# A change to a kernel

A Trainium2 kernel in raw Bass. Each change is traced through the code before it is run; then its result is given, and at the end why.

## The inputs

From the reference program:

~~~python
kernel_name = 'mk_xattn_seq_d2_seqx_r4_78b9ad'
~~~

The reference program's inputs, by name, type and shape:

~~~text
x: float32 [16, 128, 512]
ctx_2048: float32 [16, 128, 512]
L0_xattn_ln1_w: float32 [512]
L0_xattn_ln1_b: float32 [512]
L0_xattn_ln2_w: float32 [512]
L0_xattn_ln2_b: float32 [512]
L0_xattn_maa_x: float32 [512]
L0_xattn_maa_w1: float32 [512, 160]
L0_xattn_maa_w2: float32 [5, 32, 512]
L0_xattn_maa_stack: float32 [5, 512]
L0_xattn_time_decay: float32 [512]
L0_xattn_decay_w1: float32 [512, 64]
L0_xattn_decay_w2: float32 [64, 512]
L0_xattn_faaaa: float32 [32, 16]
L0_xattn_Wr: float32 [512, 512]
L0_xattn_Wk: float32 [512, 512]
L0_xattn_Wv: float32 [512, 512]
L0_xattn_Wg: float32 [512, 512]
L0_xattn_Wo: float32 [512, 512]
L0_xattn_gn_w: float32 [512]
L0_xattn_gn_b: float32 [512]
L0_xattn_ffn_maa_k: float32 [512]
L0_xattn_ffn_maa_r: float32 [512]
L0_xattn_ffn_Wk: float32 [512, 512]
L0_xattn_ffn_Wr: float32 [512, 512]
L0_xattn_ffn_Wv: float32 [512, 512]
L1_xattn_ln1_scale: float32 [512]
L1_xattn_ln1_offset: float32 [512]
L1_xattn_wq1: float32 [512, 2048]
L1_xattn_bq1: float32 [2048]
L1_xattn_wk1: float32 [512, 2048]
L1_xattn_bk1: float32 [2048]
L1_xattn_wv1: float32 [512, 2048]
L1_xattn_bv1: float32 [2048]
L1_xattn_wo1: float32 [2048, 512]
L1_xattn_bo1: float32 [512]
L1_xattn_bias_k1: float32 [1, 1, 16, 128]
L1_xattn_bias_v1: float32 [1, 1, 16, 128]
L1_xattn_ln2_scale: float32 [512]
L1_xattn_ln2_offset: float32 [512]
L1_xattn_wq2: float32 [512, 2048]
L1_xattn_bq2: float32 [2048]
L1_xattn_wk2: float32 [512, 2048]
L1_xattn_bk2: float32 [2048]
L1_xattn_wv2: float32 [512, 2048]
L1_xattn_bv2: float32 [2048]
L1_xattn_wo2: float32 [2048, 512]
L1_xattn_bo2: float32 [512]
L1_xattn_bias_k2: float32 [1, 1, 16, 128]
L1_xattn_bias_v2: float32 [1, 1, 16, 128]
L1_xattn_ln_mlp_scale: float32 [512]
L1_xattn_ln_mlp_offset: float32 [512]
L1_xattn_w_fc1: float32 [512, 2048]
L1_xattn_b_fc1: float32 [2048]
L1_xattn_w_fc2: float32 [2048, 512]
L1_xattn_b_fc2: float32 [512]
~~~

## The kernel

This version passes the check below. Parts that the changes do not touch are left out, as marked.

~~~python
import math
from contextlib import ExitStack
import numpy as np
import concourse.bass as bass
from concourse import mybir
ALU = mybir.AluOpType
ACT = mybir.ActivationFunctionType
AX = mybir.AxisListType.X
F32 = mybir.dt.float32
FR = mybir.dt.float32r
P = 128
B, L, E = 16, 128, 512
EC = E // P
NQ = B // 4
QT = 4 * L
HS = 16
EPS = 1e-5
NH, KD = 16, 128
F = 2048
SCALE = float(KD) ** -0.5
LORA = 32
# ... lines 22 to 24 left out
VEC = {n: i * EC for i, n in enumerate(VEC_NAMES)}
NV = len(VEC_NAMES) * EC
class Steps:
    def __init__(self, engine, sem, base=0):
        self.engine, self.sem, self.base, self.n = engine, sem, base, 0
    def link(self, instruction):
        self.n += 1
        instruction.then_inc(self.sem, 1)
        self.engine.wait_ge(self.sem, self.base + self.n)
# ... lines 34 to 37 left out
def layernorm_stats(v, x4, stats, mv, rstd, bn_done, stats_ready, n, steps=4):
# ... lines 39 to 43 left out
        ins = v.bn_aggr(mv[:, b, :], stats[:, b, :])
    ins.then_inc(stats_ready, 1)
def layernorm_dve(v, x4, xn4, stats, mv, std, rstd, bn_done, stats_ready, std_ready, xn0_ready, n, link):
    layernorm_stats(v, x4, stats, mv, rstd, bn_done, stats_ready, n)
    v.wait_ge(std_ready, n + 1)
    link(v.reciprocal(rstd[:, :], std[:, :]))
    for b in range(4):
        v.tensor_scalar(xn4[:, b, :], x4[:, b, :], mv[:, b, 0:1], rstd[:, b:b + 1], ALU.subtract,
                        ALU.mult).then_inc(xn0_ready, 1)
def time_mix(nc, io, x2, common):
    MIX = [None, 1, 2, 0, 3, 4]
    STEPS = 32
    with ExitStack() as ctx:
        def sb(n, s, d=F32):
            return ctx.enter_context(nc.sbuf_tensor("tm_" + n, s, d))
# ... lines 59 to 63 left out
        def ps(n, s):
            return ctx.enter_context(nc.psum_tensor("tm_" + n, s, F32))
        def sem(n):
            return ctx.enter_context(nc.semaphore("tm_" + n))
        vec, ident, eps, xq, xres, raw = [common[n] for n in ("vec", "ident", "eps", "xq", "xres", "raw")]
# ... lines 69 to 85 left out
        stats = sb("stats", [P, 4, 6])
        mv = sb("mv", [P, 4, 2])
        std = sb("std", [P, 4])
        rstd = sb("rstd", [P, 4])
# ... lines 90 to 112 left out
        first_in, const_in = sem("first_in"), sem("const_in")
        wv_in, wkr_in, spread_in, late_in = sem("wv_in"), sem("wkr_in"), sem("spread_in"), sem("late_in")
        w_hi_ready, w_ready = sem("w_hi_ready"), sem("w_ready")
        x_in = [sem("x_in%d" % b) for b in range(2)]
        s0_in, res_in, res_added = sem("s0_in"), sem("res_in"), sem("res_added")
        x2_out, cm_first_in = common["x2_out"], common["cm_first_in"]
        ready, pad_ready = sem("ready"), sem("pad_ready")
        ln_step, stats_ready, std_ready, xn0_ready = sem("ln_step"), sem("stats_ready"), sem("std_ready"), sem("xn0_ready")
        xnT_full, xn_ready, sx_ready = sem("xnT_full"), sem("xn_ready"), sem("sx_ready")
# ... lines 122 to 149 left out
        FIRST = (("vec", vec), ("ident", ident), ("prev1", prev), ("lora1", lora1), ("dec1", dec1))
        N_FIRST = 16 * len(FIRST)
# ... lines 152 to 156 left out
        def _(sp):
            def load_x(q, b):
                sp.dma_start(xq[:, b, :], io["x"][bass.ds(q * 4 + b, 1)].rearrange("a t e -> (a t) e")).then_inc(x_in[b // 3], 16)
            for b in range(4):
                load_x(0, b)
            for name, tile in FIRST:
                sp.dma_start(tile[:], io[name]).then_inc(first_in, 16)
            sp.dma_start(wv[:], io["l0w"][0]).then_inc(wv_in, 16)
            sp.dma_start(raw_lora2, io["lora2r"][:, 0:4, :]).then_inc(spread_in, 16)
            sp.dma_start(raw_lora2_last, io["lora2r"][:, 4:5, :]).then_inc(spread_in, 16)
            for name, tile in CONSTS:
                sp.dma_start(tile[:], io[name]).then_inc(const_in, 16)
            def store(q):
                sp.wait_ge(res_added, q * 4 + 4)
                sp.dma_start(x2[bass.ds(q * 4, 4)].rearrange("b t e -> t b e"), xres[:]).then_inc(x2_out, 16)
            def load_rows(q):
                sp.wait_ge(xn0_ready, q * 4)
# ... lines 174 to 185 left out
            for q in range(NQ):
                sp.wait_ge(x2_out, q * 16 + 16)
                sp.dma_start(xres[:], io["x"][bass.ds(q * 4, 4)].rearrange("b t e -> t b e")).then_inc(res_in, 16)
                if q < NQ - 2:
                    load_rows(q + 2)
                if q < NQ - 1:
# ... lines 192 to 198 stand in the diff
                sp.dma_start((wv, wk, wr)[w], io["l0w"][5 + w]).then_inc(cm_first_in, 16)
            store(NQ - 1)
        @block.gpsimd
        def _(gp):
            gp.memset(eps[:], EPS).then_inc(ready, 1)
# ... lines 204 to 209 left out
            def receptance_key(q, f):
# ... lines 211 to 218 left out
                gp.tensor_tensor(quad3(h5[:]), quad3(rr[:, f, :]), kk[:, f, :, 1:L + 1], ALU.mult).then_inc(rk_ready, 1)
            def value_lo(q, c):
                gp.wait_ge(v_hi_ready, q * 3 + c)
                gp.tensor_tensor(quad3(v_lo[:, c % 2, :]), vv[:, c, :, 0:L], quad3(v_hi[:, c % 2, :]), ALU.subtract).then_inc(v_split_ready, 1)
            def bonus(q, f):
# ... lines 224 to 226 left out
                gp.tensor_tensor(quad3(bb[:, f % 2, :]), quad3(ew[:]), vv[:, f, :, 1:L + 1], ALU.mult).then_inc(bonus_used, 1)
            def gate_mix(q, c):
                gp.wait_ge(xg_mixed, q * 4 + (c + 1))
                gp.tensor_tensor(xg[:, c, :], xg[:, c, :], sx[:, c, :], ALU.mult).then_inc(xg_ready, 1)
                gp.wait_ge(xg_ready, q * 8 + (2 * c + 1))
                gp.tensor_tensor(quad3(xg[:, c, :]), quad3(xg[:, c, :]), xn[:, c, :, 1:L + 1], ALU.add).then_inc(xg_ready, 1)
            def add_bonus(q, f):
                gp.wait_ge(att_ready, q * 4 + (f + 1))
                gp.wait_ge(bonus_used, q * 8 + (f * 2 + 2 if f < 3 else 6))
                gp.tensor_tensor(h5[:], h5[:], bb[:, f % 2, :], ALU.add).then_inc(bonus_used, 1)
            gp.wait_ge(w_ready, 1)
            gp.memset(wd[:], 0.0).then_inc(ready, 1)
# ... lines 239 to 274 left out
        def _(act):
            def roots(q):
                act.wait_ge(stats_ready, q + 1)
                act.activation(std[:, :], mv[:, :, 1], ACT.Sqrt, bias=eps[:]).then_inc(std_ready, 1)
            def norm_apply(q, b):
                if b == 0:
                    act.wait_ge(ln_step, q * 6 + 6)
                act.activation(xa[:, b, :], xq[:, b, :], ACT.Identity, bias=shiftb[:, b:b + 1],
                               scale=rstd[:, b:b + 1]).then_inc(xn0_ready, 1)
            def normalised(q, c):
                act.wait_ge(xnT_full, q * 4 + (c + 1))
                act.activation(xn[:, c, :, 1:L + 1], quad3(xnT[c]), ACT.Identity,
                               bias=vec[:, VEC["ln1_b"] + c:VEC["ln1_b"] + c + 1],
# ... lines 288 to 319 left out
            def body(q, first, last=False):
# ... lines 321 to 372 left out
                if first:
                    act.wait_ge(const_in, N_CONST)
# ... lines 375 to 377 left out
                for t in range(STEPS):
# ... lines 379 to 383 left out
                    for f in range(EC):
# ... lines 385 to 401 left out
                        if not last and t == (20, 22, 24, 28)[f]:
                            norm_apply(q + 1, f)
                    if not last and t == 15:
                        roots(q + 1)
            def joint(q):
# ... lines 407 to 410 left out
                attended(q, 3)
                square(q, 3)
                deviation(q, 3)
# ... lines 414 to 419 stand in the diff
            roots(0)
            for b in range(4):
                norm_apply(0, b)
            act.wait_ge(first_in, N_FIRST)
# ... lines 424 to 428 left out
            with act.Fori(1, NQ - 1) as q:
                body(q, False)
                joint(q)
            body(NQ - 1, False, True)
            closing(NQ - 1)
        @block.vector
        def _(v):
            def norm_stats(q, b):
                if b == 0:
                    v.wait_ge(x_in[0], q * 48 + 48)
                elif b == 3:
                    v.wait_ge(x_in[1], q * 16 + 16)
                v.bn_stats(stats[:, b, :], xq[:, b, :]).then_inc(ln_step, 1)
            def norm_gather(q):
                v.wait_ge(ln_step, q * 6 + 4)
                v.memset(rstd[:, :], 1.0)
                for b in range(4):
                    ins = v.bn_aggr(mv[:, b, :], stats[:, b, :])
                ins.then_inc(stats_ready, 1)
            def norm_scale(q):
                v.wait_ge(std_ready, q + 1)
                v.reciprocal(rstd[:, :], std[:, :]).then_inc(ln_step, 1)
            def norm_shift(q):
                v.wait_ge(ln_step, q * 6 + 5)
                v.scalar_tensor_tensor(out=shiftb[:, :], in0=mv[:, :, 0], scalar=-1.0, in1=rstd[:, :],
                                       op0=ALU.mult, op1=ALU.mult).then_inc(ln_step, 1)
            def shift(q):
# ... lines 456 to 459 left out
                for c in range(EC):
                    v.wait_ge(xn_ready, q * 4 + (c + 1))
                    v.tensor_tensor(quad3(sx[:, c, :]), xn[:, c, :, 0:L], xn[:, c, :, 1:L + 1], ALU.subtract).then_inc(sx_ready, 1)
# ... lines 463 to 489 left out
            def gated(q, f):
# ... lines 491 to 493 left out
                b_ = VEC["gn_b"] + f
# ... lines 495 to 503 left out
            def body(q, first, last=False):
# ... lines 505 to 513 left out
                for t in range(STEPS):
# ... lines 515 to 520 left out
                    v.tensor_tensor(pair4, pair4, kk[:, g:g + 1, :, 0:L].broadcast_to([P, 2, 4, L]), ALU.mult).then_inc(scanned, 1)
# ... lines 522 to 524 left out
                    for d in range(2):
                        v.tensor_tensor_scan(state[t % 2][:, d, :], wd[:, g].rearrange("p b t -> p (b t)"), pair[:, d, :], 0.0,
                                             ALU.mult, ALU.add).then_inc(scanned, 1)
# ... lines 528 to 536 left out
            def joint(q):
                more = q + 2 < NQ
                if more:
                    norm_stats(q + 2, 0)
                    norm_stats(q + 2, 1)
# ... lines 542 to 545 left out
                if more:
                    norm_stats(q + 2, 2)
                    norm_stats(q + 2, 3)
                    norm_gather(q + 2)
# ... lines 550 to 554 left out
                    mix(q + 1, 1, c)
                mixes(q + 1, 2)
                for c in range(EC):
# ... lines 558 to 565 stand in the diff
            v.memset(std[:], 1.0)
            for b in range(4):
                norm_stats(0, b)
            norm_gather(0)
            norm_scale(0)
            norm_shift(0)
            v.wait_ge(first_in, N_FIRST)
            shift(0)
            v.wait_ge(const_in, N_CONST)
            for f in range(EC):
                u = VEC["faaaa"] + f
                v.tensor_scalar(head_sum_u[:, f, :], head_sum[:], vec[:, u:u + 1], None, ALU.mult)
# ... lines 578 to 580 left out
            v.tensor_tensor(lora2p[32:64, 0:4, :], raw_lora2[32:64], lora2p[32:64, 0:4, :], ALU.subtract)
            v.tensor_tensor(lora2p[32:64, 4:5, :], raw_lora2_last[32:64], lora2p[32:64, 4:5, :], ALU.subtract).then_inc(w_ready, 1)
# ... lines 583 to 587 left out
            for q in range(1, NQ - 1):
# ... lines 589 to 593 left out
        def _(pe):
# ... lines 595 to 603 left out
            def transposes(q, c):
                pe.wait_ge(xn0_ready, q * 4 + 4)
# ... lines 606 to 608 left out
            def lora(q, k, c):
                pe.wait_ge(xf_ready, q * 20 + (c + 1))
                rows = (P, LORA)[k]
# ... lines 612 to 885 left out
            pe.wait_ge(first_in, N_FIRST)
# ... lines 887 to 894 left out
def channel_mix(nc, io, x2, x3, common, early):
    with ExitStack() as ctx:
        def sb(n, s, d=F32):
            return ctx.enter_context(nc.sbuf_tensor("cm_" + n, s, d))
        def ps(n, s):
            return ctx.enter_context(nc.psum_tensor("cm_" + n, s, F32))
        def sem(n):
            return ctx.enter_context(nc.semaphore("cm_" + n))
        vec, ident, eps, prev, xq, xres = [common[n] for n in ("vec", "ident", "eps", "prev0", "xq", "xres")]
        gate, relu, gy = [common["raw"][:, j * EC:(j + 1) * EC, :] for j in range(3)]
# ... lines 905 to 907 left out
        stats = sb("stats", [P, 4, 6])
        mv = sb("mv", [P, 4, 2])
        std = sb("std", [P, 4])
        rstd = sb("rstd", [P, 4])
        lnx = sb("lnx", [P, 4, E])
# ... lines 913 to 916 left out
        x_lo = [sb("xk_lo", [P, EC, QT], FR), sb("xr_lo", [P, EC, QT], FR)]
        k2_hi = sb("k2_hi", [P, EC, QT], FR)
        k2_lo = sb("k2_lo", [P, EC, QT], FR)
# ... lines 920 to 926 stand in the diff
        ln_step, xnT_full, xn_ready, prev_ready = sem("ln_step"), sem("xnT_full"), sem("xn_ready"), sem("prev_ready")
        sx_ready, xf_ready, hi_ready, split_ready = sem("sx_ready"), sem("xf_ready"), sem("hi_ready"), sem("split_ready")
        k_full, r_full, y_full, relu_ready = sem("k_full"), sem("r_full"), sem("y_full"), sem("relu_ready")
# ... lines 930 to 933 left out
        @block.sync
        def _(sp):
# ... lines 936 to 946 stand in the diff
                    sp.dma_start(early["sv"][:], io["wv"][0]).then_inc(early["wv_in"], 16)
                    sp.dma_start(early["hv"][:], io["head_vec"]).then_inc(early["const_in"], 16)
# ... lines 949 to 955 stand in the diff
        def _(gp):
            gp.memset(rest[:], 0.0).then_inc(x3_out, 16)
        @block.scalar
        def _(act):
            def split_w(j):
                act.wait_ge(first_in, N_FIRST)
                act.activation(w_hi[:, j], raw[j][:], ACT.Copy).then_inc(w_hi_ready, 1)
            def roots(q):
                act.wait_ge(stats_ready, q + 1)
                act.activation(std[:, :], mv[:, :, 1], ACT.Sqrt, bias=eps[:]).then_inc(std_ready, 1)
            def normalised(q):
                act.wait_ge(xnT_full, q + 1)
                for c in range(EC):
                    act.activation(xn[:, c, :, 1:L + 1], tr[:, c, :].rearrange("p (b t) -> p b t", b=4), ACT.Identity,
                                   bias=vec[:, VEC["ln2_b"] + c:VEC["ln2_b"] + c + 1],
                                   scale=vec[:, VEC["ln2_w"] + c:VEC["ln2_w"] + c + 1]).then_inc(xn_ready, 1)
# ... lines 972 to 982 left out
            def gates(q):
                for b in range(4):
# ... lines 985 to 991 stand in the diff
            mix_hi(0, 1)
# ... lines 993 to 999 stand in the diff
                mix_hi(q + 1, 0)
# ... lines 1001 to 1006 stand in the diff
                v.wait_ge(w_hi_ready, j + 1)
                v.tensor_tensor(w_lo[:, j], raw[j][:], w_hi[:, j], ALU.subtract).then_inc(w_ready, 1)
            def link(q):
                def step(ins):
# ... lines 1011 to 1022 stand in the diff
                for c in range(EC):
                    v.wait_ge(xn_ready, q * 4 + (c + 1))
                    v.tensor_tensor(sx[:, c, :].rearrange("p (b t) -> p b t", b=4), xn[:, c, :, 0:L],
                                    xn[:, c, :, 1:L + 1], ALU.subtract).then_inc(sx_ready, 1)
            def mix(q, j, name):
                for c in range(EC):
                    v.wait_ge(sx_ready, q * 4 + (c + 1))
                    m = VEC[name] + c
                    v.scalar_tensor_tensor(out=xf[j][:, c, :].rearrange("p (b t) -> p b t", b=4),
                                           in0=sx[:, c, :].rearrange("p (b t) -> p b t", b=4), scalar=vec[:, m:m + 1],
                                           in1=xn[:, c, :, 1:L + 1], op0=ALU.mult, op1=ALU.add).then_inc(xf_ready, 1)
                for c in range(EC):
                    v.wait_ge(hi_ready, q * 8 + (4 * j + c + 1))
                    v.tensor_tensor(x_lo[j][:, c, :], xf[j][:, c, :], x_hi[j][:, c, :], ALU.subtract).then_inc(split_ready, 1)
            def first_mix():
                v.tensor_copy(xn[:, :, :, 0], prev[:, :, 0:4]).then_inc(prev_ready, 1)
                v.wait_ge(prev_ready, 1)
                for c in range(EC + 1):
                    if c < EC:
                        v.wait_ge(xn_ready, c + 1)
                        v.tensor_tensor(sx[:, c, :].rearrange("p (b t) -> p b t", b=4), xn[:, c, :, 0:L],
                                        xn[:, c, :, 1:L + 1], ALU.subtract).then_inc(sx_ready, 1)
                        v.wait_ge(sx_ready, c + 1)
                        m = VEC["ffn_maa_k"] + c
                        v.scalar_tensor_tensor(out=xf[0][:, c, :].rearrange("p (b t) -> p b t", b=4),
                                               in0=sx[:, c, :].rearrange("p (b t) -> p b t", b=4), scalar=vec[:, m:m + 1],
                                               in1=xn[:, c, :, 1:L + 1], op0=ALU.mult, op1=ALU.add).then_inc(xf_ready, 1)
                    if c > 0:
                        v.wait_ge(hi_ready, c)
                        v.tensor_tensor(x_lo[0][:, c - 1, :], xf[0][:, c - 1, :], x_hi[0][:, c - 1, :], ALU.subtract).then_inc(split_ready, 1)
            def square(q):
                for c in range(EC):
                    v.wait_ge(relu_ready, q * 4 + (c + 1))
                    v.tensor_tensor(xf[0][:, c, :], relu[:, c, :], relu[:, c, :], ALU.mult).then_inc(k2_ready, 1)
                for c in range(EC):
                    v.wait_ge(k2_hi_ready, q * 4 + (c + 1))
                    v.tensor_tensor(k2_lo[:, c, :], xf[0][:, c, :], k2_hi[:, c, :], ALU.subtract).then_inc(k2_split_ready, 1)
            def add(q):
                v.wait_ge(res_in, q * 16 + 16)
                for b in range(4):
                    v.wait_ge(gate_ready, q * 4 + (b + 1))
                    v.wait_ge(y_full, q * 4 + (b + 1))
                    v.tensor_tensor(gy[:, b, :], gate[:, b, :], mm[:, b, :], ALU.mult).then_inc(gated, 1)
# ... lines 1066 to 1072 stand in the diff
            mix(0, 1, "ffn_maa_r")
# ... lines 1074 to 1080 stand in the diff
                mix(q + 1, 0, "ffn_maa_k")
# ... lines 1082 to 1095 stand in the diff
                    if read is not None:
                        pe.wait_ge(gated, read + (f + 1))
                    for c in range(EC):
# ... lines 1099 to 1102 left out
            def receptances(q):
                for b in range(4):
                    for c in range(EC):
                        pe.wait_ge(split_ready, q * 8 + (4 + c + 1))
                        ins = mm3(pe, tr[:, b, :], (x_hi[1][:, c, b * P:(b + 1) * P], x_lo[1][:, c, b * P:(b + 1) * P]),
                                  (w_hi[:, 1, c, :], w_lo[:, 1, c, :]), c == 0, c == EC - 1)
                    ins.then_inc(r_full, 1)
            def values(q):
                for b in range(4):
                    for c in range(EC):
                        pe.wait_ge(k2_split_ready, q * 4 + (c + 1 if b == 0 else 4))
# ... lines 1114 to 1120 stand in the diff
                pe.wait_ge(split_ready, c + 1)
                for f in range(EC):
                    ins = mm3(pe, mm[:, f, :], (w_hi[:, 0, c, f * P:(f + 1) * P], w_lo[:, 0, c, f * P:(f + 1) * P]),
                              (x_hi[0][:, c, :], x_lo[0][:, c, :]), c == 0, c == EC - 1)
                    if c == EC - 1:
                        ins.then_inc(k_full, 1)
            with pe.Fori(0, NQ - 1) as q:
# ... lines 1128 to 1134 stand in the diff
            receptances(NQ - 1)
            values(NQ - 1)
def cross_attend(nc, io, x3, out, common, early):
    HT = 8
    G = NH // 2
    KW = L + 1
    BANK_Q, BANK_K, BANK_O, BANK_SC = 0, 1, 2, 5
    CTX_BANKS = (7, 4)
# ... lines 1143 to 1149 stand in the diff
        def sb(n, s, d=F32):
            return ctx.enter_context(nc.sbuf_tensor("ca_" + n, s, d))
        def two(n, s):
            return (sb(n + "_hi", s, FR), sb(n + "_lo", s, FR))
        def sem(n):
            return ctx.enter_context(nc.semaphore("ca_" + n))
# ... lines 1156 to 1161 left out
        vec, ident, eps = common["vec"], common["ident"], common["eps"]
        at = common["at"]
        hv, sk, sv, bvr = early["hv"], early["sk"], early["sv"], early["bvr"]
# ... lines 1165 to 1167 left out
        xres = [common["raw"][:, 0:HT, :], early["ctx"]]
        lt = common["raw"][:, HT:HT + 4, :]
        stats = sb("stats", [P, 4, 6])
        mv = sb("mv", [P, 4, 2])
        std = sb("std", [P, 4])
        rstd = sb("rstd", [P, 4])
# ... lines 1174 to 1189 left out
        qT = [common["xres"][:, i, :] for i in range(2)]
        kT = [sb("k%d" % i, [P, 4, KW]) for i in range(2)]
        vT = [common["xq"][:, 2 * i:2 * i + 2, :].rearrange("p a (b m) -> p (a b) m", b=2) for i in range(2)]
        pr = sb("pr", [P, 4, KW])
        pT = [common["xres"][:, 2 + i, :] for i in range(2)]
# ... lines 1195 to 1197 left out
        uT = [[alias("u%d_%s" % (i, part), [P, QT], at[n] + (4096, 6144)[k], FR) for k, part in enumerate(("hi", "lo"))]
              for i, n in enumerate(("xq", "xres"))]
# ... lines 1200 to 1204 left out
        ps = ctx.enter_context(nc.psum_tensor("ca_ps", [P, 8, QT], F32))
        const_in, dv_in, wk_in, wv_in, c_in = [early[n] for n in ("const_in", "dv_in", "wk_in", "wv_in", "c_in")]
        x3_out = common["x3_out"]
        bo_in, dv_ready = sem("bo_in"), sem("dv_ready")
        x_in = [sem("x_in%d" % quad) for quad in range(2)]
        out_done = [sem("out_done%d" % quad) for quad in range(2)]
        c_hi, c_split = sem("c_hi"), sem("c_split")
# ... lines 1212 to 1218 stand in the diff
        q_full, k_full, v_full, o_full = sem("q_full"), sem("k_full"), sem("v_full"), sem("o_full")
        q_out, k_out, v_out, o_out, kcol = sem("q_out"), sem("k_out"), sem("v_out"), sem("o_out"), sem("kcol")
        sc_full, softmax_step, exp_done = sem("sc_full"), sem("softmax_step"), sem("exp_done")
# ... lines 1222 to 1228 left out
        class Unit:
            def __init__(self, h, st, g, quad):
                self.h, self.st, self.g, self.quad = h, st, g, quad
                self.n = g * 2 + ((h * 2 + st) * 16 + quad)
                self.wq = g + (h * 24 + st * 8)
                self.wkv = g + (h * 16 + st * 8)
                self.o = g * 2 + (h * 48 + st * 16 + quad)
                self.ln = (h * 3 + st) * 2 + quad
                self.stage = h * 2 + st
# ... lines 1238 to 1291 left out
        def _(sp):
# ... lines 1293 to 1326 left out
            for h in range(2):
                for i in range(16):
# ... lines 1329 to 1334 left out
                    if more:
# ... lines 1336 to 1338 left out
                        sp.dma_start(bvr[:], io["bvb"][(kv + 1) % 16]).then_inc(dv_in, 16)
# ... lines 1340 to 1343 left out
                    sp.dma_start(sk[:], io["wk"][(kv + 1) % 16]).then_inc(wk_in, 16)
# ... lines 1345 to 1373 left out
        def _(gp):
            def value_bias(i):
                gp.wait_ge(dv_in, 16 * (i + 1))
                if i > 0:
                    gp.wait_ge(v_out, i * 4)
                gp.tensor_tensor(dv[:], bvr[:, 0, :], bvr[:, 1, :], ALU.subtract).then_inc(dv_ready, 1)
# ... lines 1380 to 1385 stand in the diff
            def weight_sums(C):
                i, n = C.wq, C.ws * 10
                a11, a12 = sq[:, 0:2, 0:P], sq[:, 2:4, 0:P]
                a21, a22 = sq[:, 0:2, P:2 * P], sq[:, 2:4, P:2 * P]
                gp.wait_ge(wq_in, 16 * (i + 1))
                gp.tensor_tensor(ws_raw[:, 0], a21, a22, ALU.add).then_inc(ws_step, 1)
                gp.tensor_tensor(ws[0][:, 0], a21, a22, ALU.add).then_inc(ws_step, 1)
                gp.wait_ge(ws_step, n + 1)
                gp.tensor_tensor(ws_raw[:, 1], ws_raw[:, 0], a11, ALU.subtract).then_inc(ws_step, 1)
                gp.tensor_tensor(ws[0][:, 1], ws_raw[:, 0], a11, ALU.subtract).then_inc(ws_step, 1)
                gp.wait_ge(ws_step, n + 3)
                gp.tensor_tensor(ws_raw[:, 2], a12, ws_raw[:, 1], ALU.subtract).then_inc(ws_step, 1)
                gp.tensor_tensor(ws[0][:, 2], a12, ws_raw[:, 1], ALU.subtract).then_inc(ws_step, 1)
                gp.wait_ge(ws_step, n + 6)
                gp.tensor_tensor(ws[1][:], ws_raw[:], ws[0][:], ALU.subtract).then_inc(ws_step, 1)
            def weight_sum_in_place(C):
                a11, a21 = sq[:, 0:2, 0:P], sq[:, 0:2, P:2 * P]
                hi, lo, raw = [t[:, 0:2, P:2 * P] for t in (wq[0], wq[1], wq_raw)]
                gp.tensor_tensor(raw, a11, a21, ALU.subtract).then_inc(ws_step, 1)
                gp.tensor_tensor(hi, a11, a21, ALU.subtract).then_inc(ws_step, 1)
                gp.wait_ge(ws_step, C.ws * 10 + 9)
                gp.tensor_tensor(lo, raw, hi, ALU.subtract).then_inc(ws_step, 1)
# ... lines 1408 to 1434 left out
        def _(act):
# ... lines 1436 to 1441 left out
            def p1_out(C, out, bank):
                act.wait_ge(fast_full, C.fast * 7 + 1)
                act.activation(out, ps[:, bank, 0:HALF], ACT.Copy).then_inc(p1_read, 1)
# ... lines 1445 to 1447 left out
            def query_out(C, hd, bank):
                act.wait_ge(q_full, C.plain + (hd + 1))
                wait_apart(act)
                act.activation(qT[hd][:], ps[:, bank, :], ACT.Identity, bias=head_col(C, "bq", hd)).then_inc(q_out, 1)
            def rows_hi(C):
# ... lines 1453 to 1455 left out
                act.wait_ge(t_raw, C.rows * 4 + 2)
                act.activation(t12[C.h][0][:, C.quad], t12_raw[C.h][:, C.quad], ACT.Copy).then_inc(t_hi, 1)
                act.wait_ge(t_raw, C.rows * 4 + 3)
                act.activation(t4[0][:, C.quad], t4_raw[:, C.quad], ACT.Copy).then_inc(t_hi, 1)
                act.wait_ge(t_raw, C.rows * 4 + 4)
                act.activation(h2[0][:, 0:2, at:at + HALF], third(C), ACT.Copy).then_inc(t_hi, 1)
            def key_out(C, hd):
                act.wait_ge(k_full, C.n * 2 + (hd + 1))
                wait_apart(act)
                act.activation(kT[hd][:, :, 0:L].rearrange("p b (j s) -> p b s j", s=TB), ps[:, BANK_K, :].rearrange("p (b s j) -> p b s j", b=4, j=4), ACT.Identity,
                               bias=head_col(C, "bk", hd)).then_inc(k_out, 1)
            def exps(A, hd):
                act.wait_ge(softmax_step, A.n * 10 + (5 * hd + 2))
                for b in range(4):
                    o = (b % 2) * KW
                    ins = act.activation(pr[:, b, :], ps[:, BANK_SC + b // 2, o:o + KW], ACT.Exp,
                                         bias=nbs[hd][:, b:b + 1], scale=SCALE, accum_out=sms[hd][:, b:b + 1])
                ins.then_inc(exp_done, 1)
            def context_hi(A, hd):
                act.wait_ge(pv_full, A.n * 2 + (hd + 1))
# ... lines 1476 to 1488 stand in the diff
                        act.wait_ge(lh_dve, ln * 2 + (c + 1))
                    else:
                        act.wait_ge(lh_act, ln * 2 + (c - 1))
                    act.activation(h2[0][:, c, quad * QT:(quad + 1) * QT], lt[:, c, :], ACT.Copy).then_inc(h_hi, 1)
# ... lines 1493 to 1496 left out
            def first():
                C = Unit(0, 0, 0, 0)
                split_one(wk, sk, wk_in, wk_hi, 0)
                act.wait_ge(c_in[0], 16)
# ... lines 1501 to 1514 stand in the diff
                exps(A, 0)
                key_out(C, 0)
# ... lines 1517 to 1519 left out
                roots(C.ln)
                split_one(wk, sk, wk_in, wk_hi, C.wkv + 1)
                context_hi(A, 0)
                context_hi(A, 1)
                norm_hi(C.ln, C.st, 1)
# ... lines 1525 to 1528 left out
            def plain_slot(A, C):
                exps(A, 0)
                query_out(C, 0, BANK_Q)
                if C.quad == 0:
                    split_one(wv, sv, wv_in, wv_hi, C.wkv)
# ... lines 1534 to 1597 left out
            def gelus(M, k):
# ... lines 1599 to 1602 left out
                act.activation(gelu[:, k, :], ps[:, M.banks[k], :], ACT.Gelu,
                               bias=hv[:, bass.ds(M.g * 2 + (10 * NH + k), 1)]).then_inc(gelu_step, 1)
# ... lines 1605 to 1636 left out
        def _(v):
# ... lines 1638 to 1691 left out
            def rows_lo(C):
# ... lines 1693 to 1695 left out
                v.wait_ge(t_hi, C.rows * 3 + 2)
                v.tensor_tensor(t4[1][:, C.quad], t4_raw[:, C.quad], t4[0][:, C.quad], ALU.subtract).then_inc(t_split, 1)
                v.wait_ge(t_hi, C.rows * 3 + 3)
                v.tensor_tensor(h2[1][:, 0:2, at:at + HALF], third(C), h2[0][:, 0:2, at:at + HALF], ALU.subtract).then_inc(t_split, 1)
            def split_one(w, raw, w_hi, w_split, i):
                v.wait_ge(w_hi, i + 1)
                v.tensor_tensor(w[1][:], raw[:], w[0][:], ALU.subtract).then_inc(w_split, 1)
            def value_out(C, i):
                v.wait_ge(v_full, C.n * 2 + (i + 1))
                v.wait_ge(dv_ready, C.wkv + 1)
                v.tensor_tensor(vT[C.quad][:, 2 * i:2 * i + 2, :], ps[:, BANK_O + i, :].rearrange("p (b m) -> p b m", b=2),
                                dv[:].rearrange("p (a m) -> p a m", a=1).broadcast_to([P, 2, 256]), ALU.subtract).then_inc(v_out, 1)
            def key_col(C, hd):
                v.wait_ge(k_full, C.n * 2 + (hd + 1))
                col = (C.st * 5 + HV["bias_k"]) * NH + hd
                v.tensor_scalar(kT[hd][:, :, L:KW], hv[:, bass.ds(C.g * 2 + col, 1)].rearrange("p (a b) -> p a b", b=1).broadcast_to([P, 4, 1]),
                                1.0, None, ALU.mult).then_inc(kcol, 1)
            def row_max(A, hd):
                v.wait_ge(sc_full, A.n * 2 + (hd + 1))
                sc = ps[:, BANK_SC:BANK_SC + 2, 0:2 * KW].rearrange("p a (b k) -> p a b k", b=2)
                v.tensor_reduce(mxs[hd][:].rearrange("p (a b) -> p a b", a=2), sc, AX, ALU.max).then_inc(softmax_step, 1)
                v.wait_ge(softmax_step, A.n * 10 + (5 * hd + 1))
                v.tensor_scalar(nbs[hd][:], mxs[hd][:], -SCALE, None, ALU.mult).then_inc(softmax_step, 1)
            def normalise(A, hd):
# ... lines 1720 to 1722 left out
                v.tensor_tensor(pr[:, :, 0:L], pr[:, :, 0:L],
                                rss[hd][:].rearrange("p (a b) -> p a b", b=1).broadcast_to([P, 4, L]), ALU.mult).then_inc(softmax_step, 1)
# ... lines 1725 to 1727 left out
            def context_lo(A, hd):
                v.wait_ge(ct_hi, A.n * 2 + (hd + 1))
                v.scalar_tensor_tensor(out=cT[hd][1][:], in0=ps[:, CTX_BANKS[hd], :], scalar=head_col(A, "bias_v", hd),
                                       in1=cT[hd][0][:], op0=ALU.add, op1=ALU.subtract).then_inc(ct_split, 1)
            def add_output(U, b):
                v.wait_ge(bo_added, U.ln + 1)
                v.wait_ge(o_full, U.o * 4 + (b + 1))
                v.tensor_tensor(xres[U.h][:, U.quad * 4 + b, :], xres[U.h][:, U.quad * 4 + b, :], ps[:, BANK_O + b % 2, :],
                                ALU.add).then_inc(o_out, 1)
            def batch_stats(h, quad, batches):
# ... lines 1738 to 1744 stand in the diff
                ins.then_inc(stats_ready, 1)
            def norm_stats(ln, h, quad):
# ... lines 1747 to 1755 stand in the diff
                for b in range(4):
                    v.tensor_scalar(lt[:, b, :], xres[h][:, quad * 4 + b, :], mv[:, b, 0:1], rstd[:, b:b + 1], ALU.subtract,
                                    ALU.mult).then_inc(xn0_ready, 1)
            def norm_lo(ln, st, quad, U, added=0):
# ... lines 1760 to 1766 stand in the diff
                    v.wait_ge(h_hi, ln * 4 + (c + 1))
                    v.tensor_tensor(h2[1][:, c, quad * QT:(quad + 1) * QT], lt[:, c, :], h2[0][:, c, quad * QT:(quad + 1) * QT],
                                    ALU.subtract).then_inc(h_split, 1)
            def ctx_lo(n):
                v.wait_ge(c_hi, n + 4)
                quad = n % 2
                v.tensor_tensor(c2[1][:, :, quad * QT:(quad + 1) * QT], xres[1][:, quad * 4:quad * 4 + 4, :],
                                c2[0][:, :, quad * QT:(quad + 1) * QT], ALU.subtract).then_inc(c_split, 1)
            def first():
                C = Unit(0, 0, 0, 0)
                split_one(wk, sk, wk_hi, wk_split, 0)
                for c in range(EC):
# ... lines 1779 to 1796 stand in the diff
            def second(A, C):
                row_max(A, 0)
                if C.h == 1 and C.st == 0:
                    v.wait_ge(x_in[1], 32)
                if C.st == 1:
# ... lines 1802 to 1809 left out
                norm_apply(C.ln, C.h, 1)
# ... lines 1811 to 1815 left out
                norm_lo(C.ln, C.st, 1, A)
# ... lines 1817 to 1985 left out
        def _(pe):
# ... lines 1987 to 2061 left out
            def outputs(U, lhs, w, values=None, batches=range(4)):
                pe.wait_ge(wo_split, w + 1)
                for b in batches:
                    if values is not None and b < 2:
                        pe.wait_ge(v_out, values + (b - 1))
                    if b > 0 or not (isinstance(U.g, int) and U.o == 0):
                        pe.wait_ge(o_out, U.o * 4 + (b - 1))
                    for k in range(2):
                        if values is not None and b == 0:
                            pe.wait_ge(ct_split, U.n * 2 + (k + 1))
                        ins = mm3(pe, ps[:, BANK_O + b % 2, :], [t[:, b * L:(b + 1) * L] for t in lhs[k]],
# ... lines 2073 to 2076 left out
            def norm_transpose(ln, queries, keys):
                pe.wait_ge(q_out, queries)
                pe.wait_ge(k_out, keys)
                for b in range(4):
                    pe.wait_ge(xn0_ready, ln * 4 + (b + 1))
                    for c in range(EC):
                        ins = pe.transpose(ps[:, LN_BANKS[c], b * P:(b + 1) * P], lt[:, b, c * P:(c + 1) * P], ident[:])
# ... lines 2084 to 2089 stand in the diff
                key(C, 1)
# ... lines 2091 to 2097 stand in the diff
            def passing(A, C):
                scores(A, 0)
                pe.wait_ge(q_out, C.n * 2)
# ... lines 2101 to 2108 left out
                norm_transpose(C.ln, C.n * 2, C.n * 2 + 2)
# ... lines 2110 to 2112 left out
            def second(A, C):
                if C.h == 1 and C.st == 0:
# ... lines 2115 to 2203 left out
            whole(pe, first, second, plain_slot, slot, turn, mlp_turn, mlp_second, mlp_slot, mlp_last)
def build(nc, io, out):
    x2 = nc.dram_tensor("x2_dram", (B, L, E), F32, kind="Internal").ap()
    x3 = nc.dram_tensor("x3_dram", (B, L, E), F32, kind="Internal").ap()
    with ExitStack() as whole:
        def sb(n, s, d=F32):
            return whole.enter_context(nc.sbuf_tensor(n, s, d))
        def sem(n):
            return whole.enter_context(nc.semaphore(n))
# ... lines 2213 to 2216 left out
        common = {"vec": sb("vec", [P, NV]), "ident": sb("ident", [P, P]), "eps": sb("eps", [P, 1]),
                  "prev0": sb("prev0", [P, EC, B]), "xq": placed("xq", [P, 4, E]), "xres": placed("xres", [P, 4, E]),
                  "raw": placed("raw", [P, 3 * EC, E]), "at": at, "cm_first_in": sem("cm_first_in"),
                  "x2_out": sem("x2_out"), "x3_out": sem("x3_out")}
        time_mix(nc, io, x2, common)
# ... lines 2222 to 2228 stand in the diff
    return np.ascontiguousarray(a.reshape(-1, EC, P).transpose(2, 0, 1).reshape(P, -1))
def w_tiles(w, m):
    k, n = w.shape
    return np.ascontiguousarray(w.reshape(k // P, P, n // m, m).transpose(2, 1, 0, 3))
def layouts(i):
# ... lines 2234 to 2242 left out
    a["vec"] = vec_table(np.stack(vecs))
    a["ident"] = np.eye(P, dtype=np.float32)
# ... lines 2245 to 2294 left out
~~~

## The check

Each version is built for the chip and then run in the instruction-level simulator with its race detector on. The run must end, and the outputs must be finite and agree with the reference within bounds. A version can fail by a data race, a semaphore race, a deadlock, NaN or inf, wrong values, a read of memory that it has not written, or a refusal by the build. The simulator fills memory that was never written with NaN and refuses most reads of bytes that still belong to an earlier tile. The race detector takes semaphore waits and drains, with what follows from them, as order. Queue order serves between TensorE's matmuls and transposes, except in the row-tile case below; on another engine it does not order a compute instruction's write after an earlier compute instruction's read, whatever the distance. It also counts as data races, when nothing orders them, two engines on one PSUM bank and 32-partition quadrant, reads included; two matmuls from different row tiles of one tiling mode into one bank and quadrant; and two Pool instructions in which different Q7 cores both read or both write the same 16 partitions, the cores being counted from each operand's start partition. A wait on an engine's compute instruction covers its earlier compute instructions. Most reads of SBUF or PSUM bytes last written under another tensor's name are refused, padding included.

## Change 1, to the kernel above

~~~diff
--- before.py
+++ after.py
@@ -192,7 +192,7 @@
                     load_states(q + 1)
                     store(q)
             sp.wait_ge(xn0_ready, NQ * 4)
-            sp.dma_start(xq[:], x2[0:4].rearrange("b t e -> t b e")).then_inc(cm_first_in, 16)
+            sp.dma_start(xq[:], x2[0:4].rearrange("b t e -> t b e")).then_inc(x_in[0], 16)
             sp.dma_start(common["prev0"][:], io["prev0"]).then_inc(cm_first_in, 16)
             for w, (full, count) in enumerate(((v_full, NQ * 4), (k_full, NQ * 4), (r_full, NQ * 4))):
                 sp.wait_ge(full, count)
@@ -414,6 +414,7 @@
                 front(q + 1, False)
             def closing(q):
                 attended(q, 3)
+                roots(NQ)
                 square(q, 3)
                 deviation(q, 3)
             act.wait_ge(ready, 1)
@@ -558,8 +559,19 @@
                     if c == 3:
                         residual(q)
                     mix(q + 1, 3, c)
+            def next_rows():
+                v.wait_ge(x_in[0], NQ * 48 + 16)
+                for b in range(4):
+                    v.bn_stats(stats[:, b, :], xq[:, b, :]).then_inc(ln_step, 1)
+                norm_gather(NQ)
+                norm_scale(NQ)
+                v.wait_ge(ln_step, NQ * 6 + 5)
+                for b in range(4):
+                    v.tensor_scalar(xq[:, b, :], xq[:, b, :], mv[:, b, 0:1], rstd[:, b:b + 1], ALU.subtract,
+                                    ALU.mult).then_inc(cm_first_in, 1)
             def closing(q):
                 gated(q, 2)
+                next_rows()
                 inverse(q, 3)
                 gated(q, 3)
                 residual(q)
@@ -920,7 +932,7 @@
         tr = ps("tr", [P, 4, QT])
         mm = ps("mm", [P, 4, QT])
         first_in, x2_out, x3_out = common["cm_first_in"], common["x2_out"], common["x3_out"]
-        N_FIRST = 16 * 5
+        N_FIRST = 16 * 4 + 4
         w_hi_ready, w_ready = sem("w_hi_ready"), sem("w_ready")
         x_in, res_in, added = sem("x_in"), sem("res_in"), sem("added")
         bn_done, stats_ready, std_ready, xn0_ready = sem("bn_done"), sem("stats_ready"), sem("std_ready"), sem("xn0_ready")
@@ -936,11 +948,16 @@
             sp.wait_ge(x2_out, NQ * 16 + 16)
             def load_and_store(q, more):
                 if more:
-                    sp.wait_ge(xn0_ready, q * 4 + 4)
+                    if isinstance(q, int):
+                        sp.wait_ge(xnT_full, 1)
+                    else:
+                        sp.wait_ge(xn0_ready, q * 4)
                     sp.dma_start(xq[:], x2[bass.ds(q * 4 + 4, 4)].rearrange("b t e -> t b e")).then_inc(x_in, 16)
                 sp.wait_ge(x3_out, q * 16 + 16)
                 sp.dma_start(xres[:], x2[bass.ds(q * 4, 4)].rearrange("b t e -> t b e")).then_inc(res_in, 16)
                 if not more:
+                    sp.wait_ge(xn0_ready, q * 4)
+                    sp.dma_start(xq[:], x3[0:4].rearrange("b t e -> t b e")).then_inc(x_in, 16)
                     sp.dma_start(early["ctx"][:, 0:4, :], io["ctxT"][:, :, 0:QT]).then_inc(early["c_in"][0], 16)
                     sp.dma_start(early["ctx"][:, 4:8, :], io["ctxT"][:, :, QT:2 * QT]).then_inc(early["c_in"][1], 16)
                     sp.dma_start(early["sk"][:], io["wk"][0]).then_inc(early["wk_in"], 16)
@@ -949,7 +966,8 @@
                     sp.dma_start(early["bvr"][:], io["bvb"][0]).then_inc(early["dv_in"], 16)
                 sp.wait_ge(added, q * 4 + 4)
                 sp.dma_start(x3[bass.ds(q * 4, 4)].rearrange("b t e -> t b e"), xres[:]).then_inc(x3_out, 16)
-            with sp.Fori(0, NQ - 1) as q:
+            load_and_store(0, True)
+            with sp.Fori(1, NQ - 1) as q:
                 load_and_store(q, True)
             load_and_store(NQ - 1, False)
         @block.gpsimd
@@ -985,7 +1003,6 @@
                     act.wait_ge(r_full, q * 4 + (b + 1))
                     act.activation(gate[:, b, :], tr[:, b, :], ACT.Sigmoid).then_inc(gate_ready, 1)
             split_w(0)
-            roots(0)
             normalised(0)
             mix_hi(0, 0)
             split_w(1)
@@ -993,7 +1010,7 @@
             split_w(2)
             act.wait_ge(w_ready, 3)
             with act.Fori(0, NQ - 1) as q:
-                roots(q + 1)
+                roots(q)
                 square(q)
                 gates(q)
                 normalised(q + 1)
@@ -1001,6 +1018,7 @@
                 mix_hi(q + 1, 1)
             square(NQ - 1)
             gates(NQ - 1)
+            roots(NQ - 1)
         @block.vector
         def _(v):
             def split_w(j):
@@ -1011,12 +1029,12 @@
                     ins.then_inc(ln_step, 1)
                     v.wait_ge(ln_step, q + 1)
                 return step
-            def norm(q, first=False):
-                if first:
-                    v.wait_ge(first_in, N_FIRST)
-                else:
-                    v.wait_ge(x_in, q * 16)
+            def norm(q):
+                v.wait_ge(x_in, q * 16 + 16)
                 layernorm_dve(v, xq, lnx, stats, mv, std, rstd, bn_done, stats_ready, std_ready, xn0_ready, q, link(q))
+            def next_rows():
+                v.wait_ge(x_in, NQ * 16)
+                layernorm_dve(v, xq, xq, stats, mv, std, rstd, bn_done, stats_ready, std_ready, early["xn0_ready"], NQ - 1, link(NQ - 1))
             def shift(q):
                 v.tensor_copy(xn[:, :, :, 0], prev[:, :, bass.ds(q * 4, 4)]).then_inc(prev_ready, 1)
                 v.wait_ge(prev_ready, q + 1)
@@ -1066,7 +1084,7 @@
                     v.wait_ge(gated, q * 4 + (b + 1))
                     v.tensor_tensor(xres[:, b, :], xres[:, b, :], gy[:, b, :], ALU.add).then_inc(added, 1)
             v.memset(std[:], 1.0)
-            norm(0, True)
+            v.wait_ge(first_in, N_FIRST)
             split_w(0)
             first_mix()
             split_w(1)
@@ -1074,7 +1092,7 @@
             split_w(2)
             with v.Fori(0, NQ - 1) as q:
                 v.wait_ge(xnT_full, q + 1)
-                norm(q + 1)
+                norm(q)
                 square(q)
                 shift(q + 1)
                 v.wait_ge(k2_split_ready, q * 4 + 4)
@@ -1082,14 +1100,15 @@
                 add(q)
                 mix(q + 1, 1, "ffn_maa_r")
             square(NQ - 1)
+            next_rows()
             add(NQ - 1)
         @block.tensor
         def _(pe):
-            def transpose(q):
-                for b in range(4):
-                    pe.wait_ge(xn0_ready, q * 4 + (b + 1))
+            def transpose(rows, ready, done):
+                for b in range(4):
+                    pe.wait_ge(ready, done + (b + 1))
                     for c in range(EC):
-                        ins = pe.transpose(tr[:, c, b * P:(b + 1) * P], lnx[:, b, c * P:(c + 1) * P], ident[:])
+                        ins = pe.transpose(tr[:, c, b * P:(b + 1) * P], rows[:, b, c * P:(c + 1) * P], ident[:])
                 ins.then_inc(xnT_full, 1)
             def keys(q, read=None):
                 for f in range(EC):
@@ -1114,7 +1133,7 @@
                         ins = mm3(pe, mm[:, b, :], (k2_hi[:, c, b * P:(b + 1) * P], k2_lo[:, c, b * P:(b + 1) * P]),
                                   (w_hi[:, 2, c, :], w_lo[:, 2, c, :]), c == 0, c == EC - 1)
                     ins.then_inc(y_full, 1)
-            transpose(0)
+            transpose(xq, first_in, N_FIRST - 4)
             pe.wait_ge(xn_ready, 4)
             pe.wait_ge(w_ready, 1)
             for c in range(EC):
@@ -1128,7 +1147,7 @@
                 pe.wait_ge(w_ready, 2)
                 receptances(q)
                 pe.wait_ge(gate_ready, q * 4 + 4)
-                transpose(q + 1)
+                transpose(lnx, xn0_ready, q * 4)
                 pe.wait_ge(w_ready, 3)
                 values(q)
                 keys(q + 1, q * 4)
@@ -1143,7 +1162,7 @@
     TB = 32
     HALF = QT // 2
     Q_BANKS = (0, 2, 3, 4, 7)
-    LN_BANKS = (0, 1, 5, 6)
+    LN_BANKS, FIRST_BANKS = (0, 1, 5, 6), (0, 4, 5, 6)
     FC_BANKS = ((4, 7), (5, 6))
     HV = {"bq": 0, "bk": 1, "bias_k": 3, "bias_v": 4}
     with ExitStack() as ctx:
@@ -1212,7 +1231,7 @@
         wq_in, wo_in = sem("wq_in"), sem("wo_in")
         wq_hi, wk_hi, wv_hi, wo_hi = sem("wq_hi"), sem("wk_hi"), sem("wv_hi"), sem("wo_hi")
         wq_split, wk_split, wv_split, wo_split = sem("wq_split"), sem("wk_split"), sem("wv_split"), sem("wo_split")
-        norm_step, stats_ready, std_ready, xn0_ready = sem("norm_step"), sem("stats_ready"), sem("std_ready"), sem("xn0_ready")
+        norm_step, stats_ready, std_ready, xn0_ready = sem("norm_step"), sem("stats_ready"), sem("std_ready"), early["xn0_ready"]
         lnT_full, lh_dve, lh_act, h_hi, h_split = (sem("lnT_full"), sem("lh_dve"), sem("lh_act"),
                                                               sem("h_hi"), sem("h_split"))
         bo_added = sem("bo_added")
@@ -1380,6 +1399,8 @@
             def add_bo(h, st, quad):
                 gp.wait_ge(bo_in, 16 * (h * 3 + st + 1))
                 gp.wait_ge(xn0_ready, ((h * 3 + st) * 2 + quad) * 4 + 4)
+                if h == 0 and st == 0 and quad == 0:
+                    gp.wait_ge(x_in[0], 16)
                 for b in range(quad * 4, quad * 4 + 4):
                     ins = gp.tensor_tensor(xres[h][:, b, :], xres[h][:, b, :], bo[:], ALU.add)
                 ins.then_inc(bo_added, 1)
@@ -1476,13 +1497,13 @@
                 wait_apart(act)
                 act.activation(cT[hd][0][:], ps[:, CTX_BANKS[hd], :], ACT.Identity, bias=head_col(A, "bias_v", hd)).then_inc(ct_hi, 1)
             def roots(ln):
-                act.wait_ge(stats_ready, ln + 1)
+                act.wait_ge(stats_ready, ln)
                 act.activation(std[:, :], mv[:, :, 1], ACT.Sqrt, bias=eps[:]).then_inc(std_ready, 1)
             def norm_hi(ln, st, quad):
                 act.wait_ge(lnT_full, ln + 1)
                 for c in (2, 3):
                     w, b_ = VEC["s%d" % (st + 1)] + c, VEC["o%d" % (st + 1)] + c
-                    act.activation(lt[:, c, :], ps[:, LN_BANKS[c], :], ACT.Identity, bias=vec[:, b_:b_ + 1],
+                    act.activation(lt[:, c, :], ps[:, (LN_BANKS if ln else FIRST_BANKS)[c], :], ACT.Identity, bias=vec[:, b_:b_ + 1],
                                    scale=vec[:, w:w + 1]).then_inc(lh_act, 1)
                 for c in range(EC):
                     if c < 2:
@@ -1501,14 +1522,13 @@
                 for c in range(EC):
                     act.activation(c2[0][:, c, 0:QT], xres[1][:, c, :], ACT.Copy).then_inc(c_hi, 1)
                 split_one(wv, sv, wv_in, wv_hi, 0)
+                norm_hi(0, 0, 0)
                 act.wait_ge(const_in, 16)
                 key_out(C, 0)
-                roots(0)
                 key_out(C, 1)
                 split_q(0, 0)
                 split_q(0, 1)
                 ctx_hi(1)
-                norm_hi(0, 0, 0)
                 query_out(C, 0, BANK_Q)
                 query_out(C, 1, BANK_K)
             def second(A, C):
@@ -1738,7 +1758,7 @@
                 for b in batches:
                     v.bn_stats(stats[:, b, :], xres[h][:, quad * 4 + b, :]).then_inc(norm_step, 1)
             def joined_stats(ln):
-                v.wait_ge(norm_step, ln * 5 + 4)
+                v.wait_ge(norm_step, ln * 5 - 1)
                 v.memset(rstd[:, :], 1.0)
                 for b in range(4):
                     ins = v.bn_aggr(mv[:, b, :], stats[:, b, :])
@@ -1747,9 +1767,9 @@
                 batch_stats(h, quad, range(4))
                 joined_stats(ln)
             def norm_apply(ln, h, quad):
-                v.wait_ge(std_ready, ln + 1)
+                v.wait_ge(std_ready, ln)
                 v.reciprocal(rstd[:, :], std[:, :]).then_inc(norm_step, 1)
-                v.wait_ge(norm_step, ln * 5 + 5)
+                v.wait_ge(norm_step, ln * 5)
                 if ln > 0:
                     v.wait_ge(h_split, ln * 4)
                     v.wait_ge(t_raw, rows_summed(ln))
@@ -1760,7 +1780,7 @@
                 v.wait_ge(lnT_full, ln + 1)
                 for c in (0, 1):
                     w, b_ = VEC["s%d" % (st + 1)] + c, VEC["o%d" % (st + 1)] + c
-                    v.tensor_scalar(lt[:, c, :], ps[:, LN_BANKS[c], :], vec[:, w:w + 1], vec[:, b_:b_ + 1], ALU.mult, ALU.add).then_inc(lh_dve, 1)
+                    v.tensor_scalar(lt[:, c, :], ps[:, (LN_BANKS if ln else FIRST_BANKS)[c], :], vec[:, w:w + 1], vec[:, b_:b_ + 1], ALU.mult, ALU.add).then_inc(lh_dve, 1)
                 for c in range(EC):
                     if U is not None and c >= added:
                         add_output(U, c)
@@ -1779,18 +1799,15 @@
                     v.wait_ge(c_hi, c + 1)
                     v.tensor_tensor(c2[1][:, c, 0:QT], xres[1][:, c, :], c2[0][:, c, 0:QT], ALU.subtract).then_inc(c_split, 1)
                 split_one(wv, sv, wv_hi, wv_split, 0)
-                v.wait_ge(x_in[0], 16)
-                norm_stats(0, 0, 0)
+                norm_lo(0, 0, 0, None)
                 v.wait_ge(const_in, 16)
                 key_col(C, 0)
-                norm_apply(0, 0, 0)
                 key_col(C, 1)
                 split_q(0, 0)
                 split_q(0, 1)
                 ctx_lo(1)
                 value_out(C, 0)
                 value_out(C, 1)
-                norm_lo(0, 0, 0, None)
                 row_raws(C)
                 third_raw(C)
                 v.wait_ge(x_in[1], 16)
@@ -2084,6 +2101,11 @@
                 ins.then_inc(lnT_full, 1)
             def first():
                 C = Unit(0, 0, 0, 0)
+                pe.wait_ge(xn0_ready, 4)
+                for b in range(4):
+                    for c in range(EC):
+                        ins = pe.transpose(ps[:, FIRST_BANKS[c], b * P:(b + 1) * P], common["xq"][:, b, c * P:(c + 1) * P], ident[:])
+                ins.then_inc(lnT_full, 1)
                 for c in range(EC):
                     pe.wait_ge(c_split, c + 1)
                     key(C, 0, (c,))
@@ -2091,7 +2113,6 @@
                 value(C, 0, 0)
                 value(C, 1, 0)
                 pe.wait_ge(const_in, 16)
-                norm_transpose(0, 0, 2)
                 query(C, 0, BANK_Q)
                 query(C, 1, BANK_K)
                 pe.wait_ge(c_split, 5)
@@ -2222,7 +2243,8 @@
         early = {"hv": sb("ca_hv", [P, 11 * NH]), "ctx": placed("ca_xres1", [P, 8, E]), "sk": sb("ca_sk", [P, EC, 256]),
                  "sv": sb("ca_sv", [P, EC, 256]), "bvr": sb("ca_bvr", [P, 2, 256]),
                  "c_in": [sem("c_in%d" % quad) for quad in range(2)],
-                 "wk_in": sem("wk_in"), "wv_in": sem("wv_in"), "dv_in": sem("dv_in"), "const_in": sem("const_in")}
+                 "wk_in": sem("wk_in"), "wv_in": sem("wv_in"), "dv_in": sem("dv_in"), "const_in": sem("const_in"),
+                 "xn0_ready": sem("ca_xn0_ready")}
         channel_mix(nc, io, x2, x3, common, early)
         cross_attend(nc, io, x3, out, common, early)
 def vec_table(a):
~~~

### Trace

1. The hunks, in order.
 - Time-mix sync: the x2[0:4] load into xq now counts on x_in[0].
 - Time-mix ACT: `roots(NQ)` between `attended(q, 3)` and `square`.
 - Time-mix Vector: `next_rows` normalises xq in place, on stats, mv, rstd, ln_step, cm_first_in.
 - Channel-mix N_FIRST: 80 becomes 68.
 - Channel-mix sync: trip 0 peeled; extra load x3[0:4] into xq.
 - Channel-mix ACT, Vector, PE: norm indices fall by one; last rows go into xq; the first transpose reads xq.
 - Cross-attend: FIRST_BANKS (0,4,5,6); xn0_ready comes from early; x_in[0] wait moved to Pool; norm_step, stats_ready and std_ready counts shifted; first norm placed earlier on ACT, Vector and PE; `norm_transpose(0, 0, 2)` gone.

2. Time-mix counts. x_in[0] receives three loads per quad, so 4*48 = 192, and the new load brings 208 = `NQ * 48 + 16`. That load sits behind `sp.wait_ge(xn0_ready, NQ * 4)`, which follows quad 3's wait for 192, so no earlier wait can be met by it. ln_step gets 4+1+1 per quad: 24, then 28 after four bn_stats (`NQ * 6 + 4`), then 29 after reciprocal (`NQ * 6 + 5`). stats_ready and std_ready reach 5. All agree.

3. Can the new writes overtake old reads? ACT's `norm_apply(3, b)` reads xq, rstd and shiftb; xn0_ready 16 -> DMA -> x_in[0] 208 -> Vector orders the memset of rstd and the in-place write after them. It also orders them after quad 3's shift, because `norm_apply` waits ln_step q*6+6. stats was read by quad 3's bn_aggr, covered by stats_ready and std_ready. The in-place tensor_scalar follows the bn_stats reads by ln_step 28. The memset of rstd precedes reciprocal through stats_ready and std_ready. No gap remains here.

4. Does `roots(NQ)` form a cycle? Vector stops in `norm_scale(NQ)` until ACT passes `attended(q, 3)`. ACT's square and deviation of 3 come later and feed `inverse(q, 3)`, which Vector runs later too. The body of `attended` is left out; its name and place tie it to the attention output of head block 3, whose scans Vector issued in the body. The printed order shows no cycle.

5. cm_first_in now takes four DMAs (prev0 and three weights, 64) and four Vector increments: 68. PE waits 65, 66, 67, 68 in the first transpose. Could DMA increments stand in for Vector's? The DMAs give at most 64, so 65 needs one Vector increment, 66 two, and so on, and Vector's come in order. By the Trainium skill's page on DMA a 128-partition transfer, as each of these is, posts 16 separate +1 writes, so 65 might be met with four Vector increments and 61 from the DMAs; the transposes read only xq and ident, so no early read results. Counting each DMA as 16, three DMAs plus four is 52, so 65 needs all four. Other readers wait for 68. Whether the detector objects to mixed sources is the residual doubt; the sets that the data needs are always included.

6. Channel-mix loads. Trip 0: `xnT_full` 1, so PE has read xq; rows 4..7 load, x_in 16. Trip 1: xn0_ready 4, x_in 32. Trip 2: xn0_ready 8, x_in 48. Last: xn0_ready 12, x3[0:4], x_in 64. `norm(q)` waits 16, 32, 48; `next_rows` waits 64. The x3 read follows x3_out 64, which is the Pool memset's 16 plus stores of quads 0, 1 and 2, so quad 0 has landed.

7. Channel-mix norms. n runs 0, 1, 2, then 3; `link(q)` waits 1..4; `roots(q)` waits 1..4. lnx is rewritten at trip 1 after xnT_full 2, the transpose of its first contents; at trip 0 nobody has read it. Transposes in the loop wait xn0_ready q*4+1..4, produced by `norm(q)`. In the last one, mv and rstd are rewritten after xn0_ready 12 by way of x_in.

8. Channel-mix tail. Vector: `square(3)`, `next_rows`, `add(3)`. ACT: `square(3)`, `gates(3)`, `roots(3)`. Gates need r_full 16 from `receptances(3)`, whose inputs precede the tail. The xq load is issued before SP waits for `added`. No circle.

9. Cross-attend first transpose. xq was last written under the same name by channel mix, and xn0_ready 4 is met. Banks 0,4,5,6 avoid key's bank 1 and value's banks 2 and 3. Vector reads 0 and 4, ACT reads 5 and 6, so the two never share a bank. vT[0] lies in xq: `value_out` waits v_full, incremented by a PE instruction after the transposes, and PE completes matmuls in order, as the Trainium skill's TensorE page says.

10. Does the earlier `norm_hi(0, 0, 0)` deadlock? ACT does wv hi, then `norm_hi`, then `key_out(C, 0)`. `norm_hi` needs lnT_full 1, the first PE work, and lh_dve, which Vector gives after `split_one(wv...)`, whose wv_hi ACT has already issued. Vector's `norm_lo` needs h_hi from the same `norm_hi`. PE's `key(C, 1)` may await k_out, which comes afterwards.

11. The removed `norm_transpose(0, 0, 2)` also waited k_out 2. What now keeps `query(C, 1, BANK_K)` off bank 1 while ACT reads it in `key_out(C, 1)`? h_split no longer implies that, since `norm_hi` moved ahead. But the query needs split wq, and ACT's `split_q(0, 0)` stands after `key_out(C, 1)`. Vector's split follows wq_hi, and a wait on ACT's instruction covers its earlier ones. The body of query is left out, yet it cannot use the lo weights correctly without that order. Vector's `key_col` reads hv, not bank 1. Bank 0 for query 0 is covered by h_split, after both norm readers.

12. The moved x_in[0] wait. xres[0] quad 0 is first touched by Pool's `add_bo(0,0,0)`, now waiting x_in[0] 16; `add_output` waits bo_added. Nothing printed reads it sooner.

13. Shifted counts: ln 1 has norm_step 4 = 1*5-1, reciprocal makes 5 = 1*5; stats_ready and std_ready reach 1. ln 2: 9 and 10. xn0_ready keeps four per ln, the first four from channel mix, so ln*4+b+1 still holds. Uses in left-out lines are not decided.

14. Forecast: the riskiest new access is the query's write to bank 1, closed by the ACT order `key_out(C, 1)` before `split_q(0, 0)`. The mixed semaphore of step 5 is next, closed by the 64 limit. A pass is expected.

Verdict before the run: it passes the check (chance of passing: 80 in 100).

### Result

The version failed with a semaphore race.

~~~text
SemaphoreRace: PE (I-5269) waits for semaphore $100 cm_first_in >= 65, which can be met part-way through SP (I-115) (incremented it to 16), SP (I-117) (incremented it to 32), SP (I-119) (incremented it to 48), SP (I-121) (incremented it to 64): on hardware the wait may pass before all of it has landed.
~~~

## Why change 1 failed

Another version passed the same check. Against the failing version:

~~~diff
--- before.py
+++ after.py
@@ -1104,9 +1104,9 @@
             add(NQ - 1)
         @block.tensor
         def _(pe):
-            def transpose(rows, ready, done):
-                for b in range(4):
-                    pe.wait_ge(ready, done + (b + 1))
+            def transpose(rows, ready, counts):
+                for b in range(4):
+                    pe.wait_ge(ready, counts[b])
                     for c in range(EC):
                         ins = pe.transpose(tr[:, c, b * P:(b + 1) * P], rows[:, b, c * P:(c + 1) * P], ident[:])
                 ins.then_inc(xnT_full, 1)
@@ -1133,7 +1133,7 @@
                         ins = mm3(pe, mm[:, b, :], (k2_hi[:, c, b * P:(b + 1) * P], k2_lo[:, c, b * P:(b + 1) * P]),
                                   (w_hi[:, 2, c, :], w_lo[:, 2, c, :]), c == 0, c == EC - 1)
                     ins.then_inc(y_full, 1)
-            transpose(xq, first_in, N_FIRST - 4)
+            transpose(xq, first_in, [N_FIRST] * 4)
             pe.wait_ge(xn_ready, 4)
             pe.wait_ge(w_ready, 1)
             for c in range(EC):
@@ -1147,7 +1147,7 @@
                 pe.wait_ge(w_ready, 2)
                 receptances(q)
                 pe.wait_ge(gate_ready, q * 4 + 4)
-                transpose(lnx, xn0_ready, q * 4)
+                transpose(lnx, xn0_ready, [q * 4 + b + 1 for b in range(4)])
                 pe.wait_ge(w_ready, 3)
                 values(q)
                 keys(q + 1, q * 4)
~~~

`cm_first_in` now has two kinds of producer. Four DMAs (`prev0` and three weights) add 16 each, 64 in all, and Vector's `next_rows` adds four of 1, giving `N_FIRST = 16 * 4 + 4`, 68. `transpose(xq, first_in, N_FIRST - 4)` makes PE wait for 65, 66, 67 and 68 through `pe.wait_ge(ready, done + (b + 1))`.

The Trainium skill's DMA page says that a DMA's semaphore climbs to 16 by a +1 from each DMA engine it uses, as that engine's data lands, and that an intermediate value does not tell which bytes have landed. With all four Vector increments in, 61 from the DMAs meet 65, so some transfer is unfinished. The deciding rule, that such a wait is refused, comes from the message, which names the wait for 65 and the four SP DMAs.

The repair passes `[N_FIRST] * 4`. The total of 68 needs every increment, so no partial transfer can meet the wait.

The count settles the chip. The DMAs give at most 64, so 65 needs one Vector increment, 66 two, 67 three, 68 four, and Vector's come in order. The transposes read only those rows of `xq`, and `ident`, which no counted DMA writes; b = 3 waited for 68 already. No stale operand follows from this wait, so the repair satisfies the checker at the price of a slightly later start. Not run on a chip.

The trace in hindsight. Step 5 reached the place and the exact mix, "65 might be met with four Vector increments and 61 from the DMAs", then left it with "Whether the detector objects to mixed sources is the residual doubt". Step 14 called it closed by "the 64 limit". That limit shows that the data read are ready; it does not show that no wait can be met by different increments, which is what the check's semaphore rule forbids. It was assumed that harmless data meant an accepted wait. The values 65, 66 and 67 all lie below the total of 68 while DMA increments are outstanding, and that was printed.

Step 5's other sum, three whole DMAs plus four giving 52, treats each DMA as one jump and contradicts the sentence before it; it closes nothing. The old transposes were protected because they waited on the channel mix's `xn0_ready`, which only Vector raises, while `first_in` was waited for only at its full total. Recounting steps 2, 6, 7 and 13 gives the same numbers. No second fault was named.

To carry over. When a change adds single engine increments to a semaphore that also counts DMAs, check every wait below the full total against partial DMA increments. Judge that separately from whether the data read would be ready.
